# A change to a kernel

A Trainium2 kernel in raw Bass. Each change is traced through the code before it is run; then its result is given, and at the end why.

## The inputs

The reference program's inputs, by name, type and shape:

~~~text
x: float32 [8, 128, 128]
ctx_1024: float32 [8, 120, 128]
L0_attn_Wqkv: float32 [384, 128]
L0_attn_Wg: float32 [16, 128]
L0_attn_bg: float32 [16]
L0_attn_Wb: float32 [16, 128]
L0_attn_bb: float32 [16]
L0_attn_Wout: float32 [128, 128]
L0_xattn_Wq: float32 [128, 128]
L0_xattn_bq: float32 [128]
L0_xattn_Wk: float32 [128, 128]
L0_xattn_bk: float32 [128]
L0_xattn_Wv: float32 [128, 128]
L0_xattn_bv: float32 [128]
L0_xattn_Wo: float32 [128, 128]
L0_xattn_bo: float32 [128]
L0_ffn_W1: float32 [128, 512]
L0_ffn_b1: float32 [512]
L0_ffn_quantum_phases: float32 [512]
L0_ffn_quantum_weights_real: float32 [512]
L0_ffn_quantum_weights_imag: float32 [512]
L0_ffn_W2: float32 [512, 128]
L0_ffn_b2: float32 [128]
L1_attn_W_in: float32 [128, 512]
L1_attn_b_in: float32 [512]
L1_attn_W_x: float32 [256, 32]
L1_attn_b_x: float32 [32]
L1_attn_W_dt: float32 [256, 256]
L1_attn_b_dt: float32 [256]
L1_attn_W_out: float32 [256, 128]
L1_attn_b_out: float32 [128]
L1_attn_A_log: float32 [256, 16]
L1_attn_D_param: float32 [256]
L1_xattn_gamma_media: float32 [128]
L1_xattn_beta_media: float32 [128]
L1_xattn_gamma_lat: float32 [128]
L1_xattn_beta_lat: float32 [128]
L1_xattn_Wq: float32 [128, 1024]
L1_xattn_bq: float32 [1024]
L1_xattn_Wkv: float32 [128, 2048]
L1_xattn_bkv: float32 [2048]
L1_xattn_Wo: float32 [1024, 128]
L1_xattn_bo: float32 [128]
L1_ffn_W_r: float32 [128, 128]
L1_ffn_W_k: float32 [128, 128]
L1_ffn_W_v: float32 [128, 128]
L1_ffn_mu_r: float32 [128]
L1_ffn_mu_k: float32 [128]
~~~

## The kernel

This version passes the check below. Parts that the changes do not touch are left out, as marked.

~~~python
from contextlib import ExitStack
import numpy as np
import concourse.bass as bass
from concourse import mybir
F32 = mybir.dt.float32
BF16 = mybir.dt.bfloat16
ALU = mybir.AluOpType
ACT = mybir.ActivationFunctionType
AX = mybir.AxisListType
P = 128
B, T, D = 8, 128, 128
BT = B * T
HB = B // 2
BANK = 512
H, DH = 16, 8
C = 8
NC = T // C
TC = 120
NM = TC // 16
NK = NM * 16
FF = 512
NF = FF // P
DI = 256
NH = DI // P
NS = 16
XH = 8
KV = TC + T
EPS = 1e-5
TWO_PI = float(2 * np.pi)
PI_F = float(np.nextafter(np.float32(np.pi), np.float32(0)))
ROUND = 1.5 * 2.0 ** 23
PACKS = {
# ... lines 33 to 42 left out
ROWS = ["bo0", "b2", "b_out", "bo1", "g_med", "be_med", "g_lat", "be_lat"]
def columns(pack):
    at, out = 0, {}
    for name, n in PACKS[pack]:
        out[name] = (at, n)
        at += n
    return out, at
def decoder(nc, first, x, early, context, fold, late, rows, out):
    with ExitStack() as ctx:
        sems = {}
        def S(name):
            if name not in sems:
                sems[name] = ctx.enter_context(nc.semaphore(name))
            return sems[name]
        def sb(name, shape, dt=F32):
            return ctx.enter_context(nc.sbuf_tensor(name, shape, dt))
# ... lines 59 to 64 left out
        def W(name):
            pack, at, w = where[name]
            return tiles[pack][:, at:at + w]
        row_in = sb("rows_in", [P, len(ROWS), D])
        pick = sb("pick_wide", [3 * 2 * NS, 2 * NS, P], BF16)
        ident = W("ident")
        xrow = sb("xrow", [P, 2, B, D])
# ... lines 72 to 75 left out
        kvT = sb("kvT", [P, B, KV])
        kv_ctx = sb("kv_ctx", [P, B, D])
        kv_lat = sb("kv_lat", [P, B, D])
        fold_qk = sb("fold_qk", [P, XH, D])
        fold_vo = sb("fold_vo", [P, XH, D])
        fold_bq = sb("fold_bq", [P, XH])
        fold_bo = sb("fold_bo", [P, D])
        stats = sb("stats", [P, B, 6])
        mv = sb("mv", [P, B, 2])
        veps = sb("veps", [P, B])
        rstd = sb("rstd", [P, B])
        cstats = sb("cstats", [P, B, 6])
        cmv = sb("cmv", [P, B, 2])
        cveps = sb("cveps", [P, B])
        crstd = sb("crstd", [P, B])
        mhalf = sb("mhalf", [P, B])
        arena = sb("arena", [P, 27000])
        ps = ctx.enter_context(nc.psum_tensor("ps", [P, 8 * BANK], F32))
        NORMS = [1, 2, 3, 4, 7, 5, 6]
        def normed(n, k=B):
            return NORMS.index(n) * B + k
        def half(n, g):
            return NORMS.index(n) * 2 + g + 1
        class Arena:
            def __init__(self):
                self.at = 0
            def __call__(self, n):
                self.at += n
                assert self.at <= arena.shape[1], self.at
                return arena[:, self.at - n:self.at]
        def bank(k, n=1):
            return ps[:, k * BANK:(k + n) * BANK]
        def rows_of(ap):
            return ap.rearrange("p (b c) -> p b c", b=B)
        A = Arena()
# ... lines 111 to 124 left out
        K = A(T * DH).rearrange("p (t j) -> p t j", j=DH)
        Q = A(T * DH).rearrange("p (t j) -> p t j", j=DH)
# ... lines 127 to 133 left out
        X = A(T * 2 * DH).rearrange("p (c t n) -> p c t n", t=C, n=2 * DH)
        U = A(T * DH).rearrange("p (c t i) -> p c t i", t=C, i=DH)
        state = A(NC * DH * DH).rearrange("p (c i j) -> p c i j", i=DH, j=DH)
        Qg = A(T * DH).rearrange("p (c t j) -> p c t j", t=C, j=DH)
        NR = NC // 2
# ... lines 139 to 148 left out
        A = Arena()
# ... lines 150 to 158 left out
        A = Arena()
        u4 = A(NH * BT).rearrange("p (n t) -> p n t", n=NH)
        gz = A(NH * BT).rearrange("p (n t) -> p n t", n=NH)
        dt = A(NH * BT).rearrange("p (n t) -> p n t", n=NH)
        dtu = A(NH * BT).rearrange("p (n t) -> p n t", n=NH)
# ... lines 164 to 176 left out
        dt_e, dt_l = hist, seen
        A = Arena()
        s5_q = A(XH * BT).rearrange("p (h t) -> p h t", h=XH)
        s5_p = A(2 * 4 * KV).rearrange("p (n h k) -> p n h k", n=2, h=4)
        s5_pT = A(2 * 2 * 512).rearrange("p (n k i) -> p n k i", n=2, k=2)
        s5_z = A(2 * 512).rearrange("p (n i) -> p n i", n=2)
        s5_max = A(8).rearrange("p (n h) -> p n h", n=2)
        s5_den = A(8).rearrange("p (n h) -> p n h", n=2)
# ... lines 185 to 192 left out
        def _(sp):
            sp.dma_start(tiles["first"][:], first).then_inc(S("first_in"), 16)
            sp.dma_start(xres[:], x).then_inc(S("x_in"), 16)
            sp.dma_start(tiles["early"][:], early).then_inc(S("early_in"), 16)
            sp.dma_start(kv_ctx[0:TC], context).then_inc(S("ctx_in"), 16)
            sp.dma_start(tiles["fold"][:], fold).then_inc(S("fold_in"), 16)
            sp.dma_start(row_in[:], rows.partition_broadcast(P)).then_inc(S("rows_in"), 16)
            sp.dma_start(tiles["late"][:], late).then_inc(S("late_in"), 16)
            sp.wait_ge(S("normed"), normed(6))
            sp.dma_start(out.rearrange("b t c -> t b c"), xrow[:, 0]).then_inc(S("stored"), 16)
            sp.wait_ge(S("stored"), 16)
        @block.vector
        def _(ve):
            count = [0]
            def step(ins):
                count[0] += 1
                ins.then_inc(S("vector_step"), 1)
            def join():
                ve.wait_ge(S("vector_step"), count[0])
            def then(ins):
                step(ins)
                join()
            tt, stt, ts = nc.vector.tensor_tensor, nc.vector.scalar_tensor_tensor, nc.vector.tensor_scalar
            def add_residual(n, g, acc):
                h = slice(g * HB, (g + 1) * HB)
                if n == 1:
                    ve.wait_ge(S("x_in"), 16)
                else:
                    ve.wait_ge(S("residual"), 2 * (n - 2) + g + 1)
                ve.wait_ge(S("projected"), (n - 1) * B + (g + 1) * HB)
                then(tt(xrow[:, n % 2, h], acc.rearrange("p (b c) -> p b c", b=HB), xres[:, h], ALU.add))
            def norms(halves):
                last = None
                for n, g, src, dst, make in halves:
                    if make is not None:
                        make()
                    statistics(g, src)
                    if last:
                        norm_finish(*last)
                    ts(veps[:, g * HB:(g + 1) * HB], mv[:, g * HB:(g + 1) * HB, 1], EPS, None, ALU.add).then_inc(S("var"), 1)
                    last = (n, g, src, dst)
                norm_finish(*last)
            def stage_norms(n, k):
                return [(n, g, xrow[:, n % 2], xrow[:, n % 2], lambda g=g: add_residual(n, g, bank(k + g)))
                        for g in range(2)]
            def statistics(g, src):
                for b in range(g * HB, (g + 1) * HB):
                    step(nc.vector.bn_stats(stats[:, b], src[:, b]))
                join()
                for b in range(g * HB, (g + 1) * HB):
                    step(nc.vector.bn_aggr(mv[:, b], stats[:, b]))
                join()
            def norm_finish(n, g, src, dst):
                ve.wait_ge(S("rstd"), half(n, g))
                for b in range(g * HB, (g + 1) * HB):
                    ts(dst[:, b], src[:, b], mv[:, b, 0:1], rstd[:, b:b + 1],
                       ALU.subtract, ALU.mult).then_inc(S("normed"), 1)
                ve.wait_ge(S("normed"), normed(n, (g + 1) * HB))
            for b in range(1, B, 2):
                ve.wait_ge(S("qkv_mm"), b + 1)
                nc.vector.tensor_copy(qkvt[:, :, b], bank(b)[:, 0:3 * D + 2 * H].rearrange("p (n h) -> p n h", h=H)).then_inc(S("qkv_odd"), 1)
            ve.wait_ge(S("ctx_in"), 16)
            cr = kv_ctx
# ... lines 256 to 260 left out
            join()
            ts(cveps[0:TC], cmv[0:TC, :, 1], EPS, None, ALU.add).then_inc(S("ctx_var"), 1)
            ve.wait_ge(S("ctx_rstd"), 1)
            for b in range(B):
                ts(kv_ctx[0:TC, b], cr[0:TC, b], cmv[0:TC, b, 0:1], crstd[0:TC, b:b + 1],
                   ALU.subtract, ALU.mult).then_inc(S("ctx_norm"), 1)
            for n in range(2):
                ve.wait_ge(S("square"), n + 1)
# ... lines 269 to 271 left out
            ve.wait_ge(S("square_sum"), 2)
            ts(norm2, norm2, 1e-24, None, ALU.max).then_inc(S("square_sum"), 1)
            ve.wait_ge(S("gates"), 2)
            ve.wait_ge(S("v_turned"), 1)
# ... lines 276 to 350 left out
            def by_head(ap, g):
                return ap[:, g * HB:(g + 1) * HB].unsqueeze(2).to_broadcast([P, HB, NM, H])
            s2m, s2d, s2r = (ap.rearrange("p (b h) -> p b h", h=H) for ap in (s2_max, s2_den, s2_rden))
            s2e, s2p = (ap.rearrange("p (b m h) -> p b m h", b=B, h=H) for ap in (s2_e, s2_p))
            for g in range(2):
# ... lines 356 to 359 left out
                tt(s2e[:, h], sc.rearrange("p b (m h) -> p b m h", h=H), by_head(s2m, g),
                   ALU.subtract).then_inc(S("score0_shift"), 1)
            for g in range(2):
                h = slice(g * HB, (g + 1) * HB)
# ... lines 364 to 368 left out
            def turns_of(k):
                ve.wait_ge(S("angle"), 2 * (k + 1))
                if k:
                    ve.wait_ge(S("reduced"), k)
                then(ts(s3_t, s3_ang[:, k % 2], 1 / TWO_PI, ROUND, ALU.mult, ALU.add))
                ts(s3_t, s3_t, ROUND, TWO_PI, ALU.subtract, ALU.mult).then_inc(S("turns"), 1)
            turns_of(0)
            for k in range(NF):
# ... lines 377 to 387 left out
                ts(s3_act[:, 2 * (k % 2):2 * (k % 2) + 2, g * 512:(g + 1) * 512],
                   ang.rearrange("p (m t) -> p m t", m=2), 0.0, None, ALU.max).then_inc(S("act3"), 1)
            norms(stage_norms(3, 4))
            for g in range(2):
                h = slice(g * 512, (g + 1) * 512)
                ve.wait_ge(S("xdbl"), g + 1)
                then(nc.vector.tensor_copy(bc_parts[0:32, h], bc_f[0:32, h]))
                then(tt(bc_r[0:32, h], bc_f[0:32, h], bc_parts[0:32, h], ALU.subtract))
                then(nc.vector.tensor_copy(bc_mid[0:32, h], bc_r[0:32, h]))
                step(nc.vector.tensor_copy(bc_parts[32:64, h], bc_mid[0:32, h]))
                then(tt(bc_r[0:32, h], bc_r[0:32, h], bc_mid[0:32, h], ALU.subtract))
                nc.vector.tensor_copy(bc_parts[64:96, h], bc_r[0:32, h]).then_inc(S("bc_parts"), 1)
            ve.wait_ge(S("dt_exp"), 1)
            then(ts(dtu[:, 0], dt_e[:, 0], 1.0, None, ALU.add))
            then(ts(dtu[:, 0], dtu[:, 0], 1.0, None, ALU.subtract))
            then(tt(dtu[:, 0], dt_e[:, 0], dtu[:, 0], ALU.subtract))
            ve.wait_ge(S("dt_relu"), 1)
            tt(dt[:, 0], dt[:, 0], dtu[:, 0], ALU.add).then_inc(S("dt_part"), 1)
            for n in range(NH):
                for g in range(2):
                    ve.wait_ge(S("z_mm"), 2 * n + g + 1)
                    ts(gz[:, n, g * 512:(g + 1) * 512], bank(2 + 2 * n + g), W("b_in")[:, NH + n:NH + n + 1], None,
                       ALU.add).then_inc(S("gz_in"), 1)
            for n in range(NH):
                ve.wait_ge(S("dt_log"), n + 1)
                ve.wait_ge(S("dt_part"), n + 1)
                tt(dt[:, n], dt[:, n], dt_l[:, n], ALU.add).then_inc(S("dt"), 1)
                ve.wait_ge(S("dt"), n + 1)
                tt(dtu[:, n], dt[:, n], u4[:, n], ALU.mult).then_inc(S("dtu"), 1)
            def drive_of(k):
                s, n = k // NH, k % NH
                ve.wait_ge(S("b_wide"), s + 1)
                if k >= 3:
                    ve.wait_ge(S("scan"), k - 2)
                tt(drive[:, k % 3], dtu[:, n], b_wide[:, s % 2], ALU.mult).then_inc(S("drive"), 1)
            ve.wait_ge(S("dtu"), NH)
            drive_of(0)
            drive_of(1)
            for k in range(NS * NH):
                ve.wait_ge(S("fade"), k + 1)
                ve.wait_ge(S("drive"), k + 1)
                if k >= 2:
                    ve.wait_ge(S("read_out"), k - 1)
                elif k == 0:
                    ve.wait_ge(S("dtu"), NH)
                nc.vector.tensor_tensor_scan(hist[:, k % 2], fade[:, k % 3], drive[:, k % 3], 0.0,
                                             ALU.mult, ALU.add).then_inc(S("scan"), 1)
                if k + 2 < NS * NH:
                    drive_of(k + 2)
            ve.wait_ge(S("scan"), NS * NH)
            ve.wait_ge(S("seen_used"), NS * NH - 2)
            for g in range(2):
                h = slice(g * 512, (g + 1) * 512)
                tt(seen[:, 1, h], hist[:, 1, h], c_wide[:, (NS - 1) % 2, h], ALU.mult).then_inc(S("read_last"), 1)
            for g in range(2):
                for n in range(NH):
                    ve.wait_ge(S("y_mm"), NH * g + n + 1)
                    ve.wait_ge(S("gz"), n + 1)
                    y, z = (ap[:, n, g * 512:(g + 1) * 512] for ap in (yg, gz))
                    tt(y, bank(2 * n + g), z, ALU.mult).then_inc(S("y_gated"), 1)
            norms(stage_norms(4, 4) + [(7, g, xrow[:, 0], kv_lat[:], None) for g in range(2)])
            def shift(k):
                sim = bank(2 * (k % 2), 2).rearrange("p (h n) -> p h n", h=4)[:, :, 0:KV]
                ve.wait_ge(S("sim"), 4 * (k + 1))
                mx = s5_max[:, k % 2]
                then(nc.vector.tensor_reduce(mx, sim, AX.X, ALU.max))
                ts(mx, mx, -float(D) ** -0.5, None, ALU.mult).then_inc(S("sim_max"), 1)
            def add5(b):
                ve.wait_ge(S("y5_part"), 2 * (b + 1))
                if b == 0:
                    ve.wait_ge(S("residual"), 8)
                tt(xrow[:, 1, b], bank(7)[:, (b % 4) * D:(b % 4 + 1) * D], xres[:, b], ALU.add).then_inc(S("y5_out"), 1)
            def stat5(b):
                ve.wait_ge(S("y5_out"), b + 1)
                then(nc.vector.bn_stats(stats[:, b], xrow[:, 1, b]))
                then(nc.vector.bn_aggr(mv[:, b], stats[:, b]))
            shift(0)
            for k in range(2 * B):
                ve.wait_ge(S("exp5"), 4 * (k + 1))
                then(nc.vector.reciprocal(s5_rden[:, k % 2], s5_den[:, k % 2]))
                pr = s5_p[:, k % 2]
                tt(pr, pr, s5_rden[:, k % 2].unsqueeze(2).to_broadcast([P, 4, KV]), ALU.mult).then_inc(S("prob5"), 1)
                if k >= 4 and k % 2 == 0:
                    add5(k // 2 - 2)
                if k + 1 < 2 * B:
                    shift(k + 1)
                if k >= 4 and k % 2 == 0:
                    stat5(k // 2 - 2)
                ve.wait_ge(S("probT5_mm"), 8 * (k + 1))
                if k >= 2:
                    ve.wait_ge(S("z5_mm"), k - 1)
                nc.vector.tensor_copy(s5_pT[:, k % 2, 1], bank(5)).then_inc(S("probT5_lat"), 1)
            add5(B - 2)
            stat5(B - 2)
            ts(veps[:, 0:HB], mv[:, 0:HB, 1], EPS, None, ALU.add).then_inc(S("var"), 1)
            norm_finish(5, 0, xrow[:, 1], xrow[:, 1])
            add5(B - 1)
            stat5(B - 1)
            ts(veps[:, HB:], mv[:, HB:, 1], EPS, None, ALU.add).then_inc(S("var"), 1)
            norm_finish(5, 1, xrow[:, 1], xrow[:, 1])
            ve.wait_ge(S("one_minus_mu"), 2)
# ... lines 489 to 500 left out
            def gated_residual(g):
                h = slice(g * 512, (g + 1) * 512)
                ve.wait_ge(S("recept"), g + 1)
                ve.wait_ge(S("kv_mm"), (g + 1) * HB)
                then(tt(gate6[:, h], gate6[:, h], bank(4 + g), ALU.mult))
                then(tt(xrow[:, 0, g * HB:(g + 1) * HB], xrow[:, 1, g * HB:(g + 1) * HB],
                        gate6[:, h].rearrange("p (b c) -> p b c", b=HB), ALU.add))
            norms([(6, g, xrow[:, 0], xrow[:, 0], lambda g=g: gated_residual(g)) for g in range(2)])
        @block.gpsimd
        def _(po):
            count = [0]
            def step(ins):
                count[0] += 1
                ins.then_inc(S("pool_step"), 1)
            def join():
                po.wait_ge(S("pool_step"), count[0])
            def then(ins):
                step(ins)
                join()
# ... lines 520 to 569 left out
                    po.wait_ge(S("o_mm"), c - NR + 1)
                tt(prod_s[:, :, c % NR].rearrange("p j t i -> p t i j"), Qg[:, c].unsqueeze(2).to_broadcast([P, C, DH, DH]),
                   state[:, c].unsqueeze(1).to_broadcast([P, C, DH, DH]), ALU.mult).then_inc(S("prods"), 1)
                po.wait_ge(S("u_ready"), c + 1)
                tt(prod_a[:, :, c % NR].rearrange("p j t i -> p t i j"), att[:, c].unsqueeze(2).to_broadcast([P, C, DH, C]),
                   U[:, c].rearrange("p j i -> p i j").unsqueeze(1).to_broadcast([P, C, DH, C]),
                   ALU.mult).then_inc(S("prods"), 1)
            def power(n, g):
                h = slice(g * HB, (g + 1) * HB)
                po.wait_ge(S("var"), half(n, g))
                tt(rstd[:, h], veps[:, h], mhalf[:, h], ALU.pow).then_inc(S("rstd"), 1)
            def residual(n, g, bias):
                h = slice(g * HB, (g + 1) * HB)
                po.wait_ge(S("normed"), normed(n - 1, (g + 1) * HB))
                tt(xres[:, h], xrow[:, (n - 1) % 2, h], bias.unsqueeze(1).to_broadcast([P, HB, D]),
                   ALU.add).then_inc(S("residual"), 1)
            po.wait_ge(S("late_in"), 16)
            step(ts(s3_th[:, 0:NF], W("theta"), 1.0, None, ALU.mult))
            step(ts(s3_th[:, NF:], W("theta"), TWO_PI / 4, None, ALU.add))
# ... lines 589 to 604 left out
            then(tt(s3_cf, s3_cf, W("w_im"), ALU.mult))
            ts(s3_cf, s3_cf, 0.1, None, ALU.mult).then_inc(S("gate_factor"), 1)
            power(1, 0)
            power(1, 1)
# ... lines 609 to 612 left out
            def reduce_angle(k):
                po.wait_ge(S("turns"), k + 1)
                tt(s3_ang[:, k % 2], s3_ang[:, k % 2], s3_t, ALU.subtract).then_inc(S("reduced"), 1)
            for g in range(2):
                residual(3, g, row_in[:, ROWS.index("b2")])
            for k in range(NF):
                reduce_angle(k)
            power(3, 0)
            power(3, 1)
            residual(4, 0, row_in[:, ROWS.index("b_out")])
            residual(4, 1, row_in[:, ROWS.index("b_out")])
            for n in range(NH):
                ts(diag_d[:, n], ident, W("d_skip")[:, n:n + 1], None, ALU.mult).then_inc(S("diag_d"), 1)
            po.wait_ge(S("normed"), normed(3))
            nc.gpsimd.memset(fade.rearrange("p n (b t) -> p (n b) t", t=T)[:, :, 0:1], 0.0).then_inc(S("fade_zero"), 1)
            po.wait_ge(S("dt_exp"), 2)
            then(ts(dtu[:, 1], dt_e[:, 1], 1.0, None, ALU.add))
            then(ts(dtu[:, 1], dtu[:, 1], 1.0, None, ALU.subtract))
            then(tt(dtu[:, 1], dt_e[:, 1], dtu[:, 1], ALU.subtract))
            po.wait_ge(S("dt_relu"), 2)
            po.wait_ge(S("dt_part"), 1)
            tt(dt[:, 1], dt[:, 1], dtu[:, 1], ALU.add).then_inc(S("dt_part"), 1)
            po.wait_ge(S("a_exp"), 1)
            ts(neg_a, neg_a, -1.0, None, ALU.mult).then_inc(S("neg_a"), 1)
            for k in range(NS * NH - 1):
                s = k // NH
                po.wait_ge(S("scan"), k + 1)
                po.wait_ge(S("c_wide"), s + 1)
                if k >= 2:
                    po.wait_ge(S("seen_used"), k - 1)
                tt(seen[:, k % 2], hist[:, k % 2], c_wide[:, s % 2], ALU.mult).then_inc(S("read_out"), 1)
            for g in range(2):
                power(4, g)
            for g in range(2):
                power(7, g)
            for g in range(2):
                residual(5, g, fold_bo[:])
            po.wait_ge(S("turned"), 4 * B)
            po.wait_ge(S("normed"), normed(7))
            then(tt(kv_lat[:], kv_lat[:], row_in[:, ROWS.index("g_lat")].unsqueeze(1).to_broadcast([P, B, D]), ALU.mult))
            tt(kv_lat[:], kv_lat[:], row_in[:, ROWS.index("be_lat")].unsqueeze(1).to_broadcast([P, B, D]),
               ALU.add).then_inc(S("kv_lat"), 1)
            po.wait_ge(S("normed"), normed(4))
            ts(omm[:, 0:1], W("mu_k"), -1.0, 1.0, ALU.mult, ALU.add).then_inc(S("one_minus_mu"), 1)
            ts(omm[:, 1:2], W("mu_r"), -1.0, 1.0, ALU.mult, ALU.add).then_inc(S("one_minus_mu"), 1)
# ... lines 658 to 662 left out
        def _(ac):
            act = nc.scalar.activation
            def columns_out(n):
                for g in range(2):
                    ac.wait_ge(S("turned"), (n - 1) * B + HB * (g + 1))
                    act(xcol[:, g * HB:(g + 1) * HB], bank(6 + g).rearrange("p (b t) -> p b t", b=HB),
                        ACT.Copy).then_inc(S("xcol"), 1)
            for b in range(0, B, 2):
                ac.wait_ge(S("qkv_mm"), b + 1)
                act(qkvt[:, :, b], bank(b)[:, 0:3 * D + 2 * H].rearrange("p (n h) -> p n h", h=H), ACT.Copy).then_inc(S("qkv_even"), 1)
            ac.wait_ge(S("gates_turned"), 1)
            for n, dst in enumerate((gates[:, 0:T], gates[:, T:])):
                act(dst, bank(6)[:, n * T:(n + 1) * T], ACT.Sigmoid, bias=W("gate_bias")[:, n:n + 1]).then_inc(S("gates"), 1)
            for n in range(2):
                ac.wait_ge(S("kq_turned"), n + 1)
# ... lines 678 to 681 left out
            for dst, sem, k in ((fold_qk, "fold_qk", 0), (fold_vo, "fold_vo", 2)):
                for g in range(2):
                    ac.wait_ge(S(sem + "_mm"), 4 * (g + 1))
                    act(dst[:, 4 * g:4 * g + 4], bank(k + g).rearrange("p (h c) -> p h c", h=4), ACT.Copy).then_inc(S(sem), 1)
            ac.wait_ge(S("fold_bq_mm"), 1)
            act(fold_bq[:], bank(4)[:, 0:XH], ACT.Copy).then_inc(S("fold_bq"), 1)
            ac.wait_ge(S("late_in"), 16)
            act(pick[:], W("pick")[0:96].unsqueeze(2).to_broadcast([96, 2 * NS, P]), ACT.Copy).then_inc(S("pick"), 1)
            for g in range(2):
                ac.wait_ge(S("ctxT5_mm"), HB * (g + 1))
# ... lines 692 to 717 left out
            for g in range(2):
                ac.wait_ge(S("o0_mm"), HB * (g + 1))
                act(s2_oT[:, g * 512:(g + 1) * 512], bank(g), ACT.Identity, bias=W("bv0")).then_inc(S("o0"), 1)
            columns_out(2)
            def sine(k):
                ac.wait_ge(S("clamped"), k + 1)
                act(s3_ang[:, k % 2], s3_ang[:, k % 2], ACT.Sin).then_inc(S("sine"), 1)
            def hidden_out(k):
                if k >= 2:
                    ac.wait_ge(S("act3"), k - 1)
                for m in range(2):
                    f = 2 * (k % 2) + m
                    ac.wait_ge(S("hid_mm"), 2 * k + m + 1)
                    act(s3_ang[:, k % 2, m * 512:(m + 1) * 512], bank(2 * (k % 2) + m), ACT.Identity,
                        bias=s3_bias[:, f:f + 1], scale=0.1).then_inc(S("angle"), 1)
                for m in range(2):
                    f = 2 * (k % 2) + m
                    act(s3_hid[:, k % 2, m * 512:(m + 1) * 512], bank(2 * (k % 2) + m), ACT.Identity,
                        bias=W("b1")[:, f:f + 1]).then_inc(S("hid"), 1)
            hidden_out(0)
            for k in range(NF):
# ... lines 739 to 742 left out
            for g in range(2):
                for n in range(NH):
                    ac.wait_ge(S("u_mm"), NH * g + n + 1)
                    act(u4[:, n, g * 512:(g + 1) * 512], bank(2 * g + n), ACT.Silu,
                        bias=W("b_in")[:, n:n + 1]).then_inc(S("u_in"), 1)
            for g in range(2):
                ac.wait_ge(S("xdbl_mm"), g + 1)
                act(bc_f[0:32, g * 512:(g + 1) * 512], bank(4 + g)[0:32], ACT.Identity,
                    bias=W("b_x")[0:32]).then_inc(S("xdbl"), 1)
            for n, k in enumerate((6, 0)):
                ac.wait_ge(S("dt_mm"), n + 1)
                act(dt_e[:, n], bank(k, 2), ACT.Abs, bias=W("b_dt")[:, n:n + 1]).then_inc(S("dt_abs"), 1)
                act(dt[:, n], bank(k, 2), ACT.Relu, bias=W("b_dt")[:, n:n + 1]).then_inc(S("dt_relu"), 1)
                ac.wait_ge(S("dt_abs"), n + 1)
                act(dt_e[:, n], dt_e[:, n], ACT.Exp, scale=-1.0).then_inc(S("dt_exp"), 1)
            act(neg_a.rearrange("p n s -> p (n s)"), W("a_log"), ACT.Exp).then_inc(S("a_exp"), 1)
            for n in range(NH):
                ac.wait_ge(S("dt_exp"), n + 1)
                act(dt_l[:, n], dt_e[:, n], ACT.Ln, bias=1.0).then_inc(S("dt_log"), 1)
            ac.wait_ge(S("fade_zero"), 1)
            ac.wait_ge(S("neg_a"), 1)
            def wide(s):
                ac.wait_ge(S("wide_mm"), 2 * s + 1)
                if s >= 2:
                    ac.wait_ge(S("drive"), NH * (s - 1))
                act(b_wide[:, s % 2], bank(4, 2), ACT.Copy).then_inc(S("b_wide"), 1)
                ac.wait_ge(S("wide_mm"), 2 * s + 2)
                if s >= 2:
                    ac.wait_ge(S("read_out"), NH * (s - 1))
                act(c_wide[:, s % 2], bank(6, 2), ACT.Copy).then_inc(S("c_wide"), 1)
            wide(0)
            for s in range(NS):
                if s == 0:
                    ac.wait_ge(S("dt"), NH)
                for n in range(NH):
                    k = s * NH + n
                    if k >= 3:
                        ac.wait_ge(S("scan"), k - 2)
                    act(fade[:, k % 3].rearrange("p (b t) -> p b t", t=T)[:, :, 1:],
                        dt[:, n].rearrange("p (b t) -> p b t", t=T)[:, :, 1:], ACT.Exp,
                        scale=neg_a[:, n, s:s + 1]).then_inc(S("fade"), 1)
                if s + 1 < NS:
                    wide(s + 1)
            ac.wait_ge(S("gz_in"), 2 * NH)
            for n in range(NH):
                act(gz[:, n], gz[:, n], ACT.Silu).then_inc(S("gz"), 1)
            for g in range(2):
                ac.wait_ge(S("turned"), 3 * B + HB * (g + 1))
                act(kvT[:, g * HB:(g + 1) * HB, TC:], bank(6 + g).rearrange("p (b t) -> p b t", b=HB), ACT.Identity,
                    bias=W("be_lat"), scale=W("g_lat")).then_inc(S("kvT_lat"), 1)
            for h in range(XH):
                ac.wait_ge(S("q5_mm"), h + 1)
                act(s5_q[:, h], bank(2 * (h % 2), 2), ACT.Identity, bias=fold_bq[:, h:h + 1]).then_inc(S("q5"), 1)
            for k in range(2 * B + 2):
                if k < 2 * B:
                    ac.wait_ge(S("sim_max"), k + 1)
                    if k >= 2:
                        ac.wait_ge(S("probT5_mm"), 8 * (k - 1))
                    for h in range(4):
                        act(s5_p[:, k % 2, h], bank(2 * (k % 2), 2).rearrange("p (h n) -> p h n", h=4)[:, h, 0:KV],
                            ACT.Exp, bias=s5_max[:, k % 2, h:h + 1], scale=float(D) ** -0.5,
                            accum_out=s5_den[:, k % 2, h:h + 1]).then_inc(S("exp5"), 1)
                if 1 <= k <= 2 * B:
                    j = k - 1
                    ac.wait_ge(S("probT5_mm"), 8 * (j + 1))
                    if j >= 2:
                        ac.wait_ge(S("z5_mm"), j - 1)
                    act(s5_pT[0:TC, j % 2, 0], bank(4)[0:TC], ACT.Copy).then_inc(S("probT5_ctx"), 1)
                if k >= 2:
                    j = k - 2
                    ac.wait_ge(S("z5_mm"), j + 1)
                    if j >= 2:
                        ac.wait_ge(S("y5_part"), j - 1)
                    act(s5_z[:, j % 2], bank(6), ACT.Copy).then_inc(S("z5"), 1)
            for g in range(2):
                ac.wait_ge(S("turned"), 4 * B + HB * (g + 1))
                act(xpad[:, g * HB:(g + 1) * HB, 1:], bank(4 + g).rearrange("p (b t) -> p b t", b=HB),
                    ACT.Copy).then_inc(S("xpad"), 1)
            for g in range(2):
                ac.wait_ge(S("k6_mm"), g + 1)
# ... lines 823 to 827 left out
        def _(pe):
            mm, turn = nc.tensor.matmul, nc.tensor.transpose
            xT = W("xT").rearrange("p (b t) -> p b t", b=B)
            def turn_rows(n, src, k=6):
                for b in range(B):
                    pe.wait_ge(S("normed"), normed(n, b + 1))
                    turn(bank(k, 2)[:, b * T:(b + 1) * T], src[:, b], ident).then_inc(S("turned"), 1)
            pe.wait_ge(S("first_in"), 16)
            for b in range(B):
                mm(bank(b)[:, 0:3 * D + 2 * H], xT[:, b], W("w_qkvgb"), start=True, stop=True).then_inc(S("qkv_mm"), 1)
            pe.wait_ge(S("qkv_even"), B // 2)
            pe.wait_ge(S("qkv_odd"), B // 2)
# ... lines 840 to 927 left out
            def hidden(k):
                g = k // 2
                if k >= 2:
                    pe.wait_ge(S("hid"), 2 * (k - 1))
                pe.wait_ge(S("xcol"), 2 + g + 1)
                for m in range(2):
                    f = 2 * (k % 2) + m
                    mm(bank(2 * (k % 2) + m), W("w1")[:, f * P:(f + 1) * P], xcol[:, g * HB:(g + 1) * HB],
                       start=True, stop=True).then_inc(S("hid_mm"), 1)
            def project3(g):
                pe.wait_ge(S("act3"), 2 * (g + 1))
                for b in range(g * HB, (g + 1) * HB):
                    for f in range(NF):
                        ins = mm(bank(4, 2)[:, b * D:(b + 1) * D], s3_act[:, f, b * T:(b + 1) * T], w2[:, f],
                                 start=(f == 0), stop=(f == NF - 1))
                    ins.then_inc(S("projected"), 1)
# ... lines 944 to 948 left out
            def project4(n, g, k, sem):
                mm(bank(k), W("w_in")[:, n * P:(n + 1) * P], xcol[:, g * HB:(g + 1) * HB],
                   start=True, stop=True).then_inc(S(sem), 1)
            for g in range(2):
                pe.wait_ge(S("xcol"), 4 + g + 1)
# ... lines 954 to 966 left out
                                 start=(n == 0), stop=(n == NH - 1))
                ins.then_inc(S("dt_mm"), 1)
            pe.wait_ge(S("xdbl"), 2)
            for n in range(NH):
                for g in range(2):
                    project4(NH + n, g, 2 + 2 * n + g, "z_mm")
            pe.wait_ge(S("diag_d"), NH)
            for n in range(NH):
                if n:
                    pe.wait_ge(S("gz_in"), 2)
                else:
                    pe.wait_ge(S("dt_relu"), 2)
                for g in range(2):
                    mm(bank(2 * n + g), diag_d[:, n], u4[:, n, g * 512:(g + 1) * 512], start=True, stop=False)
            def widen(s):
                for n, sem in enumerate(("b_wide", "c_wide")):
                    if s:
                        pe.wait_ge(S(sem), s)
                    for g in range(2):
                        ins = mm(bank(4 + 2 * n + g), pick[:, n * NS + s], bc_parts[0:96, g * 512:(g + 1) * 512],
                                 start=True, stop=True)
                    ins.then_inc(S("wide_mm"), 1)
            pe.wait_ge(S("bc_parts"), 2)
            pe.wait_ge(S("pick"), 1)
            pe.wait_ge(S("gz_in"), 2 * NH)
            widen(0)
            widen(1)
            for s in range(NS):
                if s + 2 < NS:
                    widen(s + 2)
                if s + 1 < NS:
                    for n in range(NH):
                        k = s * NH + n
                        pe.wait_ge(S("read_out"), k + 1)
# ... lines 1001 to 1004 left out
            for g in range(2):
                for n in range(NH):
# ... lines 1007 to 1011 left out
                    mm(bank(2 * n + g), ident, seen[:, k % 2, g * 512:(g + 1) * 512],
                       start=False, stop=True).then_inc(S("y_mm"), 1)
            wo = W("w_out").rearrange("p (n c) -> p n c", n=NH)
            for b in range(B):
                if b % HB == 0:
                    pe.wait_ge(S("y_gated"), NH * (b // HB + 1))
                for n in range(NH):
                    ins = mm(bank(4, 2)[:, b * D:(b + 1) * D], yg[:, n, b * T:(b + 1) * T], wo[:, n],
                             start=(n == 0), stop=(n == NH - 1))
                ins.then_inc(S("projected"), 1)
            turn_rows(7, kv_lat)
            for h in range(XH):
                if h >= 2:
                    pe.wait_ge(S("q5"), h - 1)
                for g in range(2):
                    pe.wait_ge(S("kvT_lat"), g + 1)
                    ins = mm(bank(2 * (h % 2) + g), fold_qk[:, h], kvT[:, g * HB:(g + 1) * HB, TC:], start=True, stop=True)
                ins.then_inc(S("q5_mm"), 1)
            pe.wait_ge(S("q5"), XH)
            def similar(k):
                b, g = k // 2, k % 2
                if k >= 2:
                    pe.wait_ge(S("exp5"), 4 * (k - 1))
                for h in range(4):
                    mm(bank(2 * (k % 2), 2)[:, h * 256:h * 256 + KV], s5_q[:, 4 * g + h, b * T:(b + 1) * T], kvT[:, b],
                       start=True, stop=True).then_inc(S("sim"), 1)
            similar(0)
            for k in range(2 * B + 2):
                if k + 1 < 2 * B:
                    similar(k + 1)
                if k >= 2:
                    j = k - 2
                    b, g = j // 2, j % 2
                    pe.wait_ge(S("z5"), j + 1)
                    if g == 0 and b:
                        pe.wait_ge(S("y5_out"), b)
                    for h in range(4):
                        ins = mm(bank(7)[:, (b % 4) * D:(b % 4 + 1) * D], s5_z[:, j % 2, h * T:(h + 1) * T],
                                 fold_vo[:, 4 * g + h], start=(g == 0 and h == 0), stop=(g == 1 and h == 3))
                    ins.then_inc(S("y5_part"), 1)
                if k < 2 * B:
# ... lines 1053 to 1056 left out
                    for h in range(4):
                        turn(bank(4)[0:TC, h * T:(h + 1) * T], s5_p[:, k % 2, h, 0:TC], ident).then_inc(S("probT5_mm"), 1)
                        turn(bank(5)[:, h * T:(h + 1) * T], s5_p[:, k % 2, h, TC:], ident).then_inc(S("probT5_mm"), 1)
                if 1 <= k <= 2 * B:
                    j = k - 1
                    b = j // 2
                    if j == 0:
                        pe.wait_ge(S("kv_lat"), 1)
                        pe.wait_ge(S("kv_ctx"), 1)
                    else:
# ... lines 1067 to 1069 left out
                    pe.wait_ge(S("probT5_lat"), j + 1)
                    mm(bank(6), kv_lat[:, b], s5_pT[:, j % 2, 1], start=False, stop=True).then_inc(S("z5_mm"), 1)
            turn_rows(5, xrow[:, 1], 4)
            for g in range(2):
                pe.wait_ge(S("mixed"), 2 * g + 1)
                mm(bank(2 + g), W("w_k"), mixed[:, 0, g * HB:(g + 1) * HB], start=True, stop=True).then_inc(S("k6_mm"), 1)
                pe.wait_ge(S("mixed"), 2 * g + 2)
                for b in range(g * HB, (g + 1) * HB):
                    mm(bank(0, 2)[:, b * D:(b + 1) * D], mixed[:, 1, b], W("w_r"), start=True, stop=True).then_inc(S("r6_mm"), 1)
            for b in range(B):
                if b % HB == 0:
                    pe.wait_ge(S("k_act"), b // HB + 1)
                mm(bank(4, 2)[:, b * D:(b + 1) * D], kact[:, b * T:(b + 1) * T], W("w_v"),
                   start=True, stop=True).then_inc(S("kv_mm"), 1)
_INS = ["first", "x", "early", "context", "fold", "late", "rows"]
def layout(i):
    i = {k: np.asarray(v) for k, v in i.items()}
    def col(v):
        return v.reshape(-1, P).T
    def blocks(w):
        return w.reshape(-1, P, w.shape[-1]).transpose(1, 0, 2).reshape(P, -1)
    def tall(w):
        out = np.zeros((P,) + w.shape[1:], w.dtype)
        out[:w.shape[0]] = w
        return out
    def heads_t(w):
        return w.reshape(D, XH, D).transpose(2, 1, 0).reshape(D, -1)
    ch, tok = np.arange(P), np.arange(P)
    mask = (ch[:, None] // DH == tok[None, :] % H).astype(np.float32)
    v = {
        "xT": i["x"].transpose(2, 0, 1).reshape(P, BT),
        "w_qkvgb": np.concatenate([i["L0_attn_Wqkv"].reshape(3, H, DH, D).transpose(3, 0, 2, 1).reshape(D, 3 * D), i["L0_attn_Wg"].T, i["L0_attn_Wb"].T], 1),
        "gate_bias": np.stack([np.tile(i["L0_attn_bg"], B), np.tile(i["L0_attn_bb"], B)], 1),
# ... lines 1103 to 1122 left out
        "pick": tall(np.tile(np.eye(2 * NS, dtype=np.float32), (3, 1))),
# ... lines 1124 to 1131 left out
def kernel(**inputs):
# ... lines 1133 to 1137 left out
    for name in _INS:
        a = np.ascontiguousarray(packs[name])
        arrays[f"in_{name}_dram"] = a
        args.append(nc.dram_tensor(f"in_{name}_dram", a.shape, mybir.dt.from_np(a.dtype), kind="ExternalInput").ap())
    args.append(nc.dram_tensor("out_0_dram", (B, T, D), F32, kind="ExternalOutput").ap())
# ... lines 1143 to 1146 left out
~~~

## The check

Each version is built for the chip and then run in the instruction-level simulator with its race detector on. The run must end, and the outputs must be finite and agree with the reference within bounds. A version can fail by a data race, a semaphore race, a deadlock, NaN or inf, wrong values, a read of memory that it has not written, or a refusal by the build. The simulator fills memory that was never written with NaN and refuses most reads of bytes that still belong to an earlier tile.

## Change 1, to the kernel above

~~~diff
--- before.py
+++ after.py
@@ -89,13 +89,14 @@
         cveps = sb("cveps", [P, B])
         crstd = sb("crstd", [P, B])
         mhalf = sb("mhalf", [P, B])
+        lat_rstd = sb("lat_rstd", [P, B])
         arena = sb("arena", [P, 27000])
         ps = ctx.enter_context(nc.psum_tensor("ps", [P, 8 * BANK], F32))
         NORMS = [1, 2, 3, 4, 7, 5, 6]
         def normed(n, k=B):
             return NORMS.index(n) * B + k
-        def half(n, g):
-            return NORMS.index(n) * 2 + g + 1
+        def halves(n, g):
+            return 2 * (n - 1) + g + 1
         class Arena:
             def __init__(self):
                 self.at = 0
@@ -243,7 +244,7 @@
                     step(nc.vector.bn_aggr(mv[:, b], stats[:, b]))
                 join()
             def norm_finish(n, g, src, dst):
-                ve.wait_ge(S("rstd"), half(n, g))
+                ve.wait_ge(S("rstd"), halves(n, g))
                 for b in range(g * HB, (g + 1) * HB):
                     ts(dst[:, b], src[:, b], mv[:, b, 0:1], rstd[:, b:b + 1],
                        ALU.subtract, ALU.mult).then_inc(S("normed"), 1)
@@ -397,17 +398,18 @@
                 step(nc.vector.tensor_copy(bc_parts[32:64, h], bc_mid[0:32, h]))
                 then(tt(bc_r[0:32, h], bc_r[0:32, h], bc_mid[0:32, h], ALU.subtract))
                 nc.vector.tensor_copy(bc_parts[64:96, h], bc_r[0:32, h]).then_inc(S("bc_parts"), 1)
-            ve.wait_ge(S("dt_exp"), 1)
-            then(ts(dtu[:, 0], dt_e[:, 0], 1.0, None, ALU.add))
-            then(ts(dtu[:, 0], dtu[:, 0], 1.0, None, ALU.subtract))
-            then(tt(dtu[:, 0], dt_e[:, 0], dtu[:, 0], ALU.subtract))
-            ve.wait_ge(S("dt_relu"), 1)
-            tt(dt[:, 0], dt[:, 0], dtu[:, 0], ALU.add).then_inc(S("dt_part"), 1)
             for n in range(NH):
-                for g in range(2):
-                    ve.wait_ge(S("z_mm"), 2 * n + g + 1)
-                    ts(gz[:, n, g * 512:(g + 1) * 512], bank(2 + 2 * n + g), W("b_in")[:, NH + n:NH + n + 1], None,
-                       ALU.add).then_inc(S("gz_in"), 1)
+                ve.wait_ge(S("dt_exp"), n + 1)
+                then(ts(dtu[:, n], dt_e[:, n], 1.0, None, ALU.add))
+                ts(dtu[:, n], dtu[:, n], 1.0, None, ALU.subtract).then_inc(S("exp_kept"), 1)
+                if n == 0:
+                    ve.wait_ge(S("exp_kept"), 1)
+                    then(tt(dtu[:, 0], dt_e[:, 0], dtu[:, 0], ALU.subtract))
+                    ve.wait_ge(S("dt_relu"), 1)
+                    tt(dt[:, 0], dt[:, 0], dtu[:, 0], ALU.add).then_inc(S("dt_part"), 1)
+            for g in range(2):
+                ve.wait_ge(S("z_mm"), g + 1)
+                nc.vector.tensor_copy(gz[:, 0, g * 512:(g + 1) * 512], bank(2 + g)).then_inc(S("z_first"), 1)
             for n in range(NH):
                 ve.wait_ge(S("dt_log"), n + 1)
                 ve.wait_ge(S("dt_part"), n + 1)
@@ -428,8 +430,8 @@
                 ve.wait_ge(S("drive"), k + 1)
                 if k >= 2:
                     ve.wait_ge(S("read_out"), k - 1)
-                elif k == 0:
-                    ve.wait_ge(S("dtu"), NH)
+                else:
+                    ve.wait_ge(S("dt"), k + 1)
                 nc.vector.tensor_tensor_scan(hist[:, k % 2], fade[:, k % 3], drive[:, k % 3], 0.0,
                                              ALU.mult, ALU.add).then_inc(S("scan"), 1)
                 if k + 2 < NS * NH:
@@ -445,7 +447,11 @@
                     ve.wait_ge(S("gz"), n + 1)
                     y, z = (ap[:, n, g * 512:(g + 1) * 512] for ap in (yg, gz))
                     tt(y, bank(2 * n + g), z, ALU.mult).then_inc(S("y_gated"), 1)
-            norms(stage_norms(4, 4) + [(7, g, xrow[:, 0], kv_lat[:], None) for g in range(2)])
+            norms(stage_norms(4, 4))
+            for g in range(2):
+                ve.wait_ge(S("lat_rstd"), g + 1)
+                for b in range(g * HB, (g + 1) * HB):
+                    ts(kv_lat[:, b], xrow[:, 0, b], lat_rstd[:, b:b + 1], None, ALU.mult).then_inc(S("normed"), 1)
             def shift(k):
                 sim = bank(2 * (k % 2), 2).rearrange("p (h n) -> p h n", h=4)[:, :, 0:KV]
                 ve.wait_ge(S("sim"), 4 * (k + 1))
@@ -576,7 +582,7 @@
                    ALU.mult).then_inc(S("prods"), 1)
             def power(n, g):
                 h = slice(g * HB, (g + 1) * HB)
-                po.wait_ge(S("var"), half(n, g))
+                po.wait_ge(S("var"), halves(n, g))
                 tt(rstd[:, h], veps[:, h], mhalf[:, h], ALU.pow).then_inc(S("rstd"), 1)
             def residual(n, g, bias):
                 h = slice(g * HB, (g + 1) * HB)
@@ -625,9 +631,7 @@
                 ts(diag_d[:, n], ident, W("d_skip")[:, n:n + 1], None, ALU.mult).then_inc(S("diag_d"), 1)
             po.wait_ge(S("normed"), normed(3))
             nc.gpsimd.memset(fade.rearrange("p n (b t) -> p (n b) t", t=T)[:, :, 0:1], 0.0).then_inc(S("fade_zero"), 1)
-            po.wait_ge(S("dt_exp"), 2)
-            then(ts(dtu[:, 1], dt_e[:, 1], 1.0, None, ALU.add))
-            then(ts(dtu[:, 1], dtu[:, 1], 1.0, None, ALU.subtract))
+            po.wait_ge(S("exp_kept"), 2)
             then(tt(dtu[:, 1], dt_e[:, 1], dtu[:, 1], ALU.subtract))
             po.wait_ge(S("dt_relu"), 2)
             po.wait_ge(S("dt_part"), 1)
@@ -643,8 +647,11 @@
                 tt(seen[:, k % 2], hist[:, k % 2], c_wide[:, s % 2], ALU.mult).then_inc(S("read_out"), 1)
             for g in range(2):
                 power(4, g)
-            for g in range(2):
-                power(7, g)
+                h = slice(g * HB, (g + 1) * HB)
+                then(tt(lat_rstd[:, h], rstd[:, h], rstd[:, h], ALU.mult))
+                then(tt(lat_rstd[:, h], lat_rstd[:, h], mv[:, h, 1], ALU.mult))
+                then(ts(lat_rstd[:, h], lat_rstd[:, h], EPS, None, ALU.add))
+                tt(lat_rstd[:, h], lat_rstd[:, h], mhalf[:, h], ALU.pow).then_inc(S("lat_rstd"), 1)
             for g in range(2):
                 residual(5, g, fold_bo[:])
             po.wait_ge(S("turned"), 4 * B)
@@ -759,6 +766,9 @@
             for n in range(NH):
                 ac.wait_ge(S("dt_exp"), n + 1)
                 act(dt_l[:, n], dt_e[:, n], ACT.Ln, bias=1.0).then_inc(S("dt_log"), 1)
+            for g in range(2):
+                ac.wait_ge(S("z_mm"), 2 + g + 1)
+                act(gz[:, 1, g * 512:(g + 1) * 512], bank(4 + g), ACT.Copy).then_inc(S("z_second"), 1)
             ac.wait_ge(S("fade_zero"), 1)
             ac.wait_ge(S("neg_a"), 1)
             def wide(s):
@@ -772,10 +782,10 @@
                 act(c_wide[:, s % 2], bank(6, 2), ACT.Copy).then_inc(S("c_wide"), 1)
             wide(0)
             for s in range(NS):
-                if s == 0:
-                    ac.wait_ge(S("dt"), NH)
                 for n in range(NH):
                     k = s * NH + n
+                    if s == 0:
+                        ac.wait_ge(S("dt"), n + 1)
                     if k >= 3:
                         ac.wait_ge(S("scan"), k - 2)
                     act(fade[:, k % 3].rearrange("p (b t) -> p b t", t=T)[:, :, 1:],
@@ -783,25 +793,32 @@
                         scale=neg_a[:, n, s:s + 1]).then_inc(S("fade"), 1)
                 if s + 1 < NS:
                     wide(s + 1)
-            ac.wait_ge(S("gz_in"), 2 * NH)
+            ac.wait_ge(S("z_first"), 2)
+            ac.wait_ge(S("z_second"), 2)
             for n in range(NH):
-                act(gz[:, n], gz[:, n], ACT.Silu).then_inc(S("gz"), 1)
-            for g in range(2):
+                act(gz[:, n], gz[:, n], ACT.Silu, bias=W("b_in")[:, NH + n:NH + n + 1]).then_inc(S("gz"), 1)
+            def queries_out(g, k):
                 ac.wait_ge(S("turned"), 3 * B + HB * (g + 1))
                 act(kvT[:, g * HB:(g + 1) * HB, TC:], bank(6 + g).rearrange("p (b t) -> p b t", b=HB), ACT.Identity,
                     bias=W("be_lat"), scale=W("g_lat")).then_inc(S("kvT_lat"), 1)
-            for h in range(XH):
-                ac.wait_ge(S("q5_mm"), h + 1)
-                act(s5_q[:, h], bank(2 * (h % 2), 2), ACT.Identity, bias=fold_bq[:, h:h + 1]).then_inc(S("q5"), 1)
+                for h in range(XH):
+                    ac.wait_ge(S("q5_mm"), g * XH + h + 1)
+                    act(s5_q[:, h, g * 512:(g + 1) * 512], bank(k + h % 4), ACT.Identity,
+                        bias=fold_bq[:, h:h + 1]).then_inc(S("q5"), 1)
+            def exponentials(k):
+                ac.wait_ge(S("sim_max"), k + 1)
+                if k >= 2:
+                    ac.wait_ge(S("probT5_mm"), 8 * (k - 1))
+                for h in range(4):
+                    act(s5_p[:, k % 2, h], bank(2 * (k % 2), 2).rearrange("p (h n) -> p h n", h=4)[:, h, 0:KV],
+                        ACT.Exp, bias=s5_max[:, k % 2, h:h + 1], scale=float(D) ** -0.5,
+                        accum_out=s5_den[:, k % 2, h:h + 1]).then_inc(S("exp5"), 1)
+            queries_out(0, 0)
+            exponentials(0)
+            queries_out(1, 4)
             for k in range(2 * B + 2):
-                if k < 2 * B:
-                    ac.wait_ge(S("sim_max"), k + 1)
-                    if k >= 2:
-                        ac.wait_ge(S("probT5_mm"), 8 * (k - 1))
-                    for h in range(4):
-                        act(s5_p[:, k % 2, h], bank(2 * (k % 2), 2).rearrange("p (h n) -> p h n", h=4)[:, h, 0:KV],
-                            ACT.Exp, bias=s5_max[:, k % 2, h:h + 1], scale=float(D) ** -0.5,
-                            accum_out=s5_den[:, k % 2, h:h + 1]).then_inc(S("exp5"), 1)
+                if 1 <= k < 2 * B:
+                    exponentials(k)
                 if 1 <= k <= 2 * B:
                     j = k - 1
                     ac.wait_ge(S("probT5_mm"), 8 * (j + 1))
@@ -973,7 +990,7 @@
             pe.wait_ge(S("diag_d"), NH)
             for n in range(NH):
                 if n:
-                    pe.wait_ge(S("gz_in"), 2)
+                    pe.wait_ge(S("z_first"), 2)
                 else:
                     pe.wait_ge(S("dt_relu"), 2)
                 for g in range(2):
@@ -988,7 +1005,7 @@
                     ins.then_inc(S("wide_mm"), 1)
             pe.wait_ge(S("bc_parts"), 2)
             pe.wait_ge(S("pick"), 1)
-            pe.wait_ge(S("gz_in"), 2 * NH)
+            pe.wait_ge(S("z_second"), 2)
             widen(0)
             widen(1)
             for s in range(NS):
@@ -1019,15 +1036,20 @@
                     ins = mm(bank(4, 2)[:, b * D:(b + 1) * D], yg[:, n, b * T:(b + 1) * T], wo[:, n],
                              start=(n == 0), stop=(n == NH - 1))
                 ins.then_inc(S("projected"), 1)
-            turn_rows(7, kv_lat)
-            for h in range(XH):
-                if h >= 2:
-                    pe.wait_ge(S("q5"), h - 1)
-                for g in range(2):
-                    pe.wait_ge(S("kvT_lat"), g + 1)
-                    ins = mm(bank(2 * (h % 2) + g), fold_qk[:, h], kvT[:, g * HB:(g + 1) * HB, TC:], start=True, stop=True)
-                ins.then_inc(S("q5_mm"), 1)
-            pe.wait_ge(S("q5"), XH)
+            def turn_latents(g):
+                for b in range(g * HB, (g + 1) * HB):
+                    pe.wait_ge(S("normed"), normed(7, b + 1))
+                    turn(bank(6, 2)[:, b * T:(b + 1) * T], kv_lat[:, b], ident).then_inc(S("turned"), 1)
+            def queries(g, k):
+                pe.wait_ge(S("kvT_lat"), g + 1)
+                for h in range(XH):
+                    if h >= 4:
+                        pe.wait_ge(S("q5"), g * XH + h - 3)
+                    mm(bank(k + h % 4), fold_qk[:, h], kvT[:, g * HB:(g + 1) * HB, TC:],
+                       start=True, stop=True).then_inc(S("q5_mm"), 1)
+            turn_latents(0)
+            queries(0, 0)
+            turn_latents(1)
             def similar(k):
                 b, g = k // 2, k % 2
                 if k >= 2:
@@ -1035,9 +1057,13 @@
                 for h in range(4):
                     mm(bank(2 * (k % 2), 2)[:, h * 256:h * 256 + KV], s5_q[:, 4 * g + h, b * T:(b + 1) * T], kvT[:, b],
                        start=True, stop=True).then_inc(S("sim"), 1)
+            pe.wait_ge(S("q5"), XH)
             similar(0)
+            similar(1)
+            queries(1, 4)
+            pe.wait_ge(S("q5"), 2 * XH)
             for k in range(2 * B + 2):
-                if k + 1 < 2 * B:
+                if 1 <= k < 2 * B - 1:
                     similar(k + 1)
                 if k >= 2:
                     j = k - 2
~~~

### Trace

1. The hunks in order.
 - `lat_rstd` [P, B] is added; `half` becomes `halves`, counting `2 * (n - 1) + g + 1`.
 - `norm_finish` waits on `halves`.
 - DVE softplus: `dtu[:, n]` add and subtract for both n, new semaphore `exp_kept`; `gz[:, 0]` is copied from banks 2, 3 with `z_first`.
 - The scan wait for k < 2 becomes `dt >= k + 1`.
 - Norm 7 is replaced by scaling `xrow[:, 0]` by `lat_rstd` into `kv_lat`.
 - `power` uses `halves`; the Pool engine keeps only the last steps for `dtu[:, 1]`; Pool computes `lat_rstd` after `power(4, g)`.
 - ACT copies banks 4, 5 into `gz[:, 1]` with `z_second`; fades wait `dt >= n + 1`; Silu takes a bias; queries run per half.
 - PE: waits on `z_first` and `z_second`; `turn_latents`, `queries(0, 0)`, `queries(1, 4)`, and `similar(1)` move.

2. Counts of `var` and `rstd`. Norm 7 no longer raises either. Norms 1 to 4 give 8, so norm 5 needs 9 and 10, and norm 6 needs 11 and 12. `halves(5, 0)` = 9 and `halves(6, 1)` = 12. The parameter `halves` of `norms` hides the function only inside `norms`; `norm_finish` is a sibling and reaches the outer one. `normed` keeps 7 in `NORMS`, and the eight new scalings still raise it from 32 to 40, as `normed(7)` = 40 asks.

3. Softplus. At n = 0 DVE adds, joins, subtracts with `exp_kept` 1, waits for it, subtracts from `dt_e[:, 0]`, then raises `dt_part` to 1. At n = 1 it waits `dt_exp >= 2`, adds, joins, and raises `exp_kept` to 2. Pool waits `exp_kept >= 2`, so its read of `dtu[:, 1]` follows both DVE writes, and `dt_exp` 2 is implied for `dt_e[:, 1]`. Pool then waits `dt_part >= 1` and raises it to 2. Only DVE raises `exp_kept`. This part is ordered.

4. Does scan 0 overwrite `dt_e`, which is `hist`, too early? `ve.wait_ge(S("dtu"), NH)` still stands before `drive_of(0)`. It implies `dt` 2, hence `dt_log` 2 and `dt_part` 2, so Ln and Pool have finished with both halves. The removed wait was a repeat. ACT's fade for n = 0 reads only `dt[:, 0]`, complete at `dt` 1; `dt[:, 1]` waits for 2.

5. PSUM for z. `project4(NH + n, g, 2 + 2 * n + g, "z_mm")` puts n = 0 in banks 2, 3 and n = 1 in 4, 5. DVE waits `z_mm` 1 and 2; ACT waits 3 and 4. PE writes banks 2, 3 again for diag n = 1 after `z_first >= 2`, and banks 4, 5 in `widen(0)` after `z_second >= 2`. ACT reaches its copies after Ln, which needs only `dt_exp` 2, so no cycle forms. Silu waits for both counts and its bias `b_in` column NH + n replaces the former add. The values agree.

6. Queries. `queries(0, 0)`: h = 0..3 fill banks 0..3; h = 4 waits `q5 >= 1`, h = 7 waits 4. ACT reads bank h % 4 and raises `q5` to 8. Banks 0..3 were last read for `y_gated`, and PE has waited for 4 of those. `turn_latents(1)` writes bank 7. PE waits `q5 >= 8`, then `similar(0)` takes banks 0, 1 and `similar(1)` banks 2, 3. Both have b = 0 and read columns 0..127 of `s5_q`, from half 0. `queries(1, 4)` waits `kvT_lat >= 2`, after ACT has read bank 7; bank 6 was read at `kvT_lat` 1. Its h = 4 waits `q5 >= 9`, h = 7 waits 12.

7. Can that order hang? ACT runs `exponentials(0)` before `queries_out(1, 4)` and needs `sim_max` 1, which needs `sim` 4 from `similar(0)`, issued before `queries(1, 4)`. `turn_latents(1)` also precedes it and needs only `normed` 40 from DVE. Then PE waits `q5 >= 16` and starts k = 0 with the transposes into banks 4, 5, which ACT has drained. At k = 1 `similar(2)` waits `exp5 >= 4` for banks 0, 1. At k = 14 `similar(15)` is the last; all sixteen are issued. No cycle.

8. The value of `lat_rstd`. The rows after norm 4 have mean about 0 and variance var·rstd². The chain squares `rstd`, multiplies by `mv[:, h, 1]`, adds EPS and raises to the power in `mhalf`. That is the second norm's factor. `mv` is complete before `var` 7 and 8, and DVE's next write of it, in `stat5`, comes after DVE has waited for `lat_rstd` 2.

9. Same-engine neighbours of the new Pool block. `power(4, 0)` ends in `tt(rstd[:, h], veps[:, h], mhalf[:, h], ALU.pow).then_inc(S("rstd"), 1)`. The next Pool instruction is `then(tt(lat_rstd[:, h], rstd[:, h], rstd[:, h], ALU.mult))`. What makes the read of `rstd[:, 0:4]` wait for the write? The pow raises `rstd` to 7, and Pool never waits on `S("rstd")`; only DVE does, in `norm_finish`. The pow is not passed through `step`, so `pool_step` does not count it, and `then` joins only after the read has been issued. `po.wait_ge(S("var"), ...)` precedes the write. Nothing stands between the two.

10. Does queue order close it? The Trainium skill's GPSIMD page says completion gates what waits on the instruction's semaphore and does not hold back the next Pool instruction; its silicon hazard is stated for partitions of a different core. Here each core reads its own 16 partitions, so the page does not establish stale bytes on the chip. It supplies no completion order either. The printed kernel waits for its own engine in such pairs: `then` around every in-place Pool chain, `ve.wait_ge(S("drive"), k + 1)` before the scan, `ac.wait_ge(S("dt_abs"), n + 1)` before Exp. A race detector that needs those waits finds a write and a read of `rstd` unordered here. At g = 1 the pair recurs on columns 4..7. The later three steps are each joined, and DVE's reads of `lat_rstd` follow its semaphore.

11. Remaining places. SBUF grows by 32 bytes per partition. The scalar operand `lat_rstd[:, b:b + 1]` is [P, 1] fp32, and Pool touches no PSUM. Left-out lines hold the later `power` calls and part of the arena layout; nothing is assumed of them.

12. Weighing: semaphore counts, PSUM banks and progress close. One access stays open on every schedule: Pool reads `rstd` immediately after its own pow with no wait on that pow's completion. The forecast is a data race on `rstd` at `power(4, 0)`.

Verdict before the run: it fails with a data race (chance of passing: 8 in 100).

### Result

The version failed with a data race.

~~~text
RaceCondition: Single-core race (core 0)
READ(rstd) without proper synchronization with prior op WRITE(rstd) which is Pool instruction #136, but this READ is only synchronized with Pool instructions through #135.
Prior Instruction I-1550 :  PL TensorTensor wait:S[var]>=7 out=[dt.float32@rstd_set:[[8, 128], [1, 4]]] in=[dt.float32@veps_set:[[8, 128], [1, 4]], dt.float32@mhalf_set:[[8, 128], [1, 4]]] op=AluOpType.pow  update:S[rstd]++1
Current Instruction I-1551 :  PL TensorTensor out=[dt.float32@lat_rstd_set:[[8, 128], [1, 4]]] in=[dt.float32@rstd_set:[[8, 128], [1, 4]], dt.float32@rstd_set:[[8, 128], [1, 4]]] op=AluOpType.mult  update:S[pool_step]++1
~~~

## Trying a fix

Step 9 found this fault: I-1550, Pool instruction #136, writes `rstd` columns 0 to 3 and raises `rstd`; I-1551 reads them, synchronized only through #135. Pool must wait for `halves(4, g)` on `rstd` before each new product, which also covers columns 4 to 7.

~~~diff
--- before.py
+++ after.py
@@ -649,4 +649,5 @@
                 power(4, g)
                 h = slice(g * HB, (g + 1) * HB)
+                po.wait_ge(S("rstd"), halves(4, g))
                 then(tt(lat_rstd[:, h], rstd[:, h], rstd[:, h], ALU.mult))
                 then(tt(lat_rstd[:, h], lat_rstd[:, h], mv[:, h, 1], ALU.mult))
~~~

The waits ask for 7 and 8 on `rstd`, the counts that the two pows of norm 4 reach, so each product follows its write. Pool has already issued the pow, so no cycle forms. The later `lat_rstd` steps are joined, and no semaphore gains an increment. The remaining risk is a fault further on that the first one hid, in the split queries or in arena overlaps on left-out lines, or a value outside the bounds. Chance of passing: 85 in 100.

The patched version passed the check.

The run confirms that the two waits, for 7 and 8 on `rstd`, close the reported pair and that the split queries and the new `lat_rstd` values pass in the simulator; the patched version was not run on a chip. The patch cures the fault: each product needs its own pow complete. The try's "The later `lat_rstd` steps are joined" holds for the two middle steps only: the last, the pow into `lat_rstd`, is not joined, and DVE waits for it on `S("lat_rstd")`. The change stays whole, and the printed lines show no second place to mend.

## Why change 1 failed

The rule, from the message, is that the checker requires synchronization with a prior write even when both instructions are on the Pool engine.

In the passing kernel the printed `power(4, g)` calls had no Pool read of `rstd` after them. DVE read it in `norm_finish`, after its wait on `S("rstd")`.

Harm on a chip is unclear. Both instructions start at partition 0 and cover the same partitions, so each core reads only what it wrote. The stale bytes that the Trainium skill's GPSIMD page describes are those of a different core's partitions, which is not this pair, and no run on a chip is shown.

The trace in hindsight. Step 9 decided it, and the message reports the pair that it named. Step 10's "The later three steps are each joined" is loose: each of them is issued after a join on the step before it, but the last, the pow into `lat_rstd`, is itself not joined and raises only `S("lat_rstd")`, on which DVE waits. Step 9's "Pool never waits on `S("rstd")`" and step 10's "every in-place Pool chain" extend over Pool lines that are left out, but the faulty pair is printed whole. The pass of the patched version supports the closings of steps 2 to 8 in the simulator: the counts, the `dt_e` reuse, the bank reuse, the progress of the query order and the `lat_rstd` values. Step 10's doubt about the chip stays open.

To carry over. When a change makes an instruction read a buffer that an earlier instruction of the same engine writes, perhaps inside a helper, check that between the write and the read the engine has an explicit drain or waits for a count that is reached only once that write is complete: the write's own semaphore, or one raised by something ordered after it. A join that counts only instructions before the write, or one placed after the read, does not give the checker the order.
